# A change to a kernel

A Trainium2 kernel in raw Bass. Each change is traced through the code before it is run; then its result is given, and at the end why.

## The inputs

From the reference program:

~~~python
kernel_name = 'mk_conv_preact_d4_conv_nchw2048_r4_1588b6'
~~~

The reference program's inputs, by name, type and shape:

~~~text
x: float32 [4, 512, 16, 32]
L0_conv_gate_w: float32 [8, 512]
L0_conv_w1: float32 [8, 1024, 512]
L0_conv_w2: float32 [8, 512, 1024]
L0_conv_w3: float32 [8, 1024, 512]
L1_conv_w3: float32 [512, 1, 3]
L1_conv_w7: float32 [512, 1, 7]
L1_conv_w15: float32 [512, 1, 15]
L1_conv_w_mix: float32 [32, 96]
L2_conv_w3: float32 [512, 1, 3]
L2_conv_w7: float32 [512, 1, 7]
L2_conv_w15: float32 [512, 1, 15]
L2_conv_w_mix: float32 [32, 96]
L3_conv_w3: float32 [512, 1, 3]
L3_conv_w7: float32 [512, 1, 7]
L3_conv_w15: float32 [512, 1, 15]
L3_conv_w_mix: float32 [32, 96]
~~~

## The kernel

This version passes the check below. Parts that the changes do not touch are left out, as marked.

~~~python
import concourse.bass as bass
from concourse import mybir
from contextlib import ExitStack
from dataclasses import dataclass
P = 128
BATCH, SEQ, D, F, E = 4, 512, 512, 1024, 8
QUARTERS = SEQ // P
TILES = BATCH * QUARTERS
TOKENS = BATCH * SEQ
TOP_K = 2
KD = D // P
KF = F // P
# ... lines 13 to 15 left out
MAX_BLOCKS = (TOP_K * TOKENS + E * (P - 1)) // P
COLUMNS = MAX_BLOCKS + 3
# ... lines 18 to 27 left out
PAIR = 2
# ... lines 29 to 106 left out
BANKS = 5
# ... lines 108 to 131 left out
        def sem(name):
            return ctx.enter_context(nc.semaphore(name))
# ... lines 134 to 169 left out
def experts_part(nc, block, lasting_ctx, x, gate_wT, w13T, w2T, acc, taps, mixT, filters, lasting):
# ... lines 171 to 179 left out
    with ExitStack() as ctx:
# ... lines 181 to 183 left out
            return ctx.enter_context(nc.psum_tensor(name, shape, f32))
        def sem(name):
            return lasting_ctx.enter_context(nc.semaphore(name))
        front = sb("front", [P, 2 * KD * 2 * F + KD * P], f32r)
        w13_hi, w13_lo = (front[:, n * KD * 2 * F:(n + 1) * KD * 2 * F].rearrange("p (k t n) -> p k t n", k=KD, t=2) for n in range(2))
        xT_hi = front[:, 2 * KD * 2 * F:].rearrange("p (k n) -> p k n", k=KD)
        rows = sb("rows", [P, TILES, D])
        w13_raw = sb("w13_raw", [P, KD, 2, F])
        w2_raw = sb("w2_raw", [P, KF, D])
        w2_hi = sb("w2_hi", [P, KF, D], f32r)
        w2_lo = sb("w2_lo", [P, KF, D], f32r)
        hT_hi = sb("hT_hi", [P, KF, P], f32r)
        hT_lo = sb("hT_lo", [P, KF, P], f32r)
        xT_lo = sb("xT_lo", [P, KD, P], f32r)
        block_row = sb("block_row", [P, D])
        silu = sb("silu", [P, F])
        hidden = sb("hidden", [P, F])
        from_row = sb("from_row", [P, COLUMNS], i32)
        fetch = sb("fetch", [P, 1], i32)
        gate_sb = sb("gate_sb", [P, KD, HD])
        logits_T = sb("logits_T", [P, SEQ])
        pick_expert = sb("pick_expert", [P, E])
        early_w2 = w2_raw[:, :, :].rearrange("p k n -> p (k n)")
        late_rows = rows[:, :, :].rearrange("p i n -> p (i n)")
        filter_sb = late_rows[:, 0:4 * LAGS].rearrange("p (i s n) -> p i s n", i=2, s=2)
        taps_sb = late_rows[:, 4 * LAGS:4 * LAGS + CHUNKS * sum(SCALES)].rearrange("p (c k) -> p c k", c=CHUNKS)
        mix_at = 4 * LAGS + CHUNKS * sum(SCALES)
        mix_sb = late_rows[:, mix_at:mix_at + CHUNKS * 3 * HD].rearrange("p (c s d) -> p c s d", c=CHUNKS, s=3)
        gate_xT = early_w2.rearrange("p (s k n) -> p s k n", s=2, k=KD)
        place = w2_hi[:, :, :].rearrange("p k n -> p (k n)").rearrange("p (j i s) -> p j i s", j=TOP_K, s=P)
        id_block = w2_lo[:, :, :].rearrange("p k n -> p (k n)")[:, 0:TOP_K * TILES * COLUMNS].rearrange(
            "p (j i c) -> p j i c", j=TOP_K, i=TILES)
        at_block = late_rows[:, 0:TOP_K * TILES * COLUMNS].rearrange("p (j i c) -> p j i c", j=TOP_K, i=TILES)
        weight_block = w2_lo[:, :, :].rearrange("p k n -> p (k n)")[:, TOP_K * TILES * COLUMNS:(1 + PARTS_OF_WEIGHT) * TOP_K * TILES * COLUMNS].rearrange(
            "p (j i v c) -> p j i v c", j=TOP_K, i=TILES, v=PARTS_OF_WEIGHT)
        weight_part = sb("weight_part", [P, PARTS_OF_WEIGHT, TOP_K, TILES], f32r)
        pad_row = y_row[:, :]
        row_id = sb("row_id", [P, COLUMNS])
        no_row = sb("no_row", [P, COLUMNS])
        bn = sb("bn", [P, BATCH, QUARTERS, 6])
        mv = sb("mv", [P, BATCH, 2])
        gmv = sb("gmv", [P, BATCH, 2])
        dev = sb("dev", [P, BATCH, 2])
        rstd = sb("rstd", [P, BATCH, 4])
        ids = sb("ids", [P, TILES])
        pad_id = sb("pad_id", [P, 1])
        rev = sb("rev", [P, E])
        thresholds = sb("thresholds", [P, TILES])
        eq, score, pick1, pick2, lg2, mask, slot = (
            hidden[:, n * P:(n + 1) * P].rearrange("p (i e) -> p i e", e=E) for n in range(7))
        both_picks, both_slots = (hidden[:, n * P:(n + 2) * P].rearrange("p (j i e) -> p j i e", j=TOP_K, e=E) for n in (2, 0))
        restart, totals, running = (
            silu[:, n * P:(n + 1) * P].rearrange("p (e i) -> p e i", i=TILES) for n in range(3))
        from_here, ones, slot_row = (silu[:, n * P:(n + 1) * P] for n in range(3, 6))
        best = silu[:, 6 * P:7 * P].rearrange("p (n i) -> p n i", n=8)
        over = silu[:, 7 * P:8 * P].rearrange("p (e n) -> p e n", e=E)
        nblocks = sb("nblocks", [P, 4, E])
        slot_id = sb("slot_id", [P, TOP_K, TILES], i32)
        slot_low = sb("slot_low", [P, TOP_K, TILES])
        slot_base = sb("slot_base", [P, TOP_K, TILES])
        block_row_at = sb("block_row_at", [P, COLUMNS])
        pick_weight = sb("pick_weight", [P, TOP_K, TILES])
        pair_end_ok = lasting.pair_end_ok
        pair_over = sb("pair_over", [1, PAIR, TILES])
        pair_end = sb("pair_end", [1, PAIR])
        xT_ps = ps("xT_ps", [P, 512])
        gate_ps = ps("gate_ps", [P, 2, 512])
        up_ps = ps("up_ps", [P, 2, 512])
# ... lines 252 to 258 stand in the diff
        gate_in = sem("gate_in")
        acc_ready = sem("acc_ready")
        consts = sem("consts")
        pool_step = sem("pool_step")
        d_step = sem("d_step")
        averaged = sem("averaged")
        stat_ps = sem("stat_ps")
        centred = sem("centred")
        rooted = sem("rooted")
        normed = sem("normed")
        gxT_ps = sem("gxT_ps")
        gxT_sb = sem("gxT_sb")
        gate_done = sem("gate_done")
        pick_expert_ok = sem("pick_expert_ok")
        logits_T_ok = sem("logits_T_ok")
        logits = sem("logits")
        ranks = sem("ranks")
        mask_ready = sem("mask_ready")
        gap_ready = sem("gap_ready")
# ... lines 278 to 284 stand in the diff
        route_ok = sem("route_ok")
        fetch_ok = sem("fetch_ok")
        put_ok = sem("put_ok")
        normal_out = sem("normal_out")
        w13_in = [sem(f"w13_in{k}") for k in range(KD)]
        w2_in = [sem(f"w2_in{k}") for k in range(2)]
        w13_hi_ok = sem("w13_hi_ok")
        w2_hi_ok = sem("w2_hi_ok")
        row_in = sem("row_in")
        xT_done = sem("xT_done")
        xT_hi_ok = sem("xT_hi_ok")
        xT_ok = sem("xT_ok")
        silu_ok = sem("silu_ok")
        hidden_ok = sem("hidden_ok")
        hT_done = sem("hT_done")
        hT_hi_ok = sem("hT_hi_ok")
        hT_ok = sem("hT_ok")
        y_ok = sem("y_ok")
        values_ok = sem("values_ok")
        y_free = sem("y_free")
        passed = sem("passed")
        taps_in = sem("taps_in")
        filter_zero = sem("filter_zero")
        product_ok = sem("product_ok")
        filter_hi_ok = sem("filter_hi_ok")
        filter_ok = sem("filter_ok")
        def by_group(q):
            return filters[q, :, q * HD:q * HD + CHUNKS * P // HD * 2 * LAGS].rearrange("r (a n) -> r a n", n=2 * LAGS)
        def load_w13(eng, e, k):
            eng.dma_start(w13_raw[:, k], w13T[bass.ds(e, 1), k].rearrange("o p t n -> (o p) t n"))\
               .then_inc(w13_in[k], 16)
        def load_w2(eng, e, half):
            k = slice(half * KF // 2, (half + 1) * KF // 2)
            eng.dma_start(w2_raw[:, k], w2T[bass.ds(e, 1), :, k].rearrange("o p t n -> (o p) t n"))\
               .then_inc(w2_in[half], 16)
        def all_blocks(eng, new_expert, body, after_first):
            def one_expert(e, first):
                if not isinstance(e, int):
                    new_expert(e, first)
                body(e, first, True)
                after_first(e, first)
                last = last_block_of(eng, table, e)
                with eng.If(last > first):
                    with eng.Fori(first + 1, last + 1) as g:
                        body(e, g, False)
            one_expert(0, 0)
            with eng.Fori(1, E) as e:
                one_expert(e, last_block_of(eng, table, e - 1) + 1)
        @block.sync
        def _(sp):
            for b in range(BATCH):
                sp.dma_start(rows[:, b * QUARTERS:(b + 1) * QUARTERS, 0:D], x_rows[b]).then_inc(x_in[b], 16)
            for k in range(KD):
                load_w13(sp, 0, k)
            for b in range(BATCH):
                sp.wait_ge(normed, b + 1)
                sp.dma_start(normal_rows[b], rows[:, b * QUARTERS:(b + 1) * QUARTERS, 0:D]).then_inc(normal_out, 16)
            sp.wait_ge(normal_out, 16 * BATCH)
            sp.wait_ge(logits, BATCH)
            sp.dma_start(taps_sb, taps).then_inc(taps_in, 16)
            sp.dma_start(mix_sb, mixT).then_inc(taps_in, 16)
            for half in range(2):
                load_w2(sp, 0, half)
            sp.wait_ge(xT_done, 1)
            with sp.Fori(1, E) as e:
                for k in range(KD):
                    sp.wait_ge(w13_ok, (e - 1) * KD + k + 1)
                    if k >= 2:
# ... lines 353 to 364 left out
        def _(pool):
            steps = [0]
            def step(ins):
                steps[0] += 1
                ins.then_inc(pool_step, 1)
                pool.wait_ge(pool_step, steps[0])
# ... lines 371 to 390 left out
            step(nc.gpsimd.iota(ids[:, :].rearrange("p (b q) -> p b q", q=QUARTERS),
                                pattern=[[SEQ, BATCH], [1, QUARTERS]], base=1, channel_multiplier=QUARTERS,
                                allow_small_or_imprecise_dtypes=True))
            step(nc.gpsimd.iota(block_row_at[:, :], pattern=[[P, COLUMNS]], base=0, channel_multiplier=0,
# ... lines 395 to 397 left out
            step(nc.gpsimd.iota(thresholds[:, :], pattern=[[P, TILES]], base=0, channel_multiplier=0,
                                allow_small_or_imprecise_dtypes=True))
            step(nc.gpsimd.memset(thresholds[:, 0:1], -1.0))
            step(nc.gpsimd.iota(slot_row, pattern=[[1, P]], base=0, channel_multiplier=0,
# ... lines 402 to 445 left out
        def _(act):
            act.sem_inc(y_ok, FREE)
            act.dma_start(gate_sb[:, :, :], gate_wT).then_inc(gate_in, 16)
            def root(b):
                act.wait_ge(rooted, 2 * b + 1)
                nc.scalar.activation(rstd[:, b, 1:2], rstd[:, b, 0:1], ACT.Sqrt).then_inc(rooted, 1)
            def copy_gate_xT(b, chunks):
                if b >= 2 and 0 in chunks:
                    act.wait_ge(gate_done, b - 1)
                for k in chunks:
                    act.wait_ge(gxT_ps, KD * b + k + 1)
                    nc.scalar.activation(gate_xT[:, b % 2, k, :], gate_banks[k], ACT.Copy).then_inc(gxT_sb, 1)
            def copy_logits_T(b):
                act.wait_ge(gate_done, b + 1)
                if b:
                    act.wait_ge(logits, b)
                nc.scalar.activation(logits_T[:, :], xT_ps[:, :], ACT.Copy).then_inc(logits_T_ok, 1)
            root(0)
            for b in range(BATCH):
                copy_gate_xT(b, range(KD - 1))
                if b + 1 < BATCH:
                    root(b + 1)
                copy_gate_xT(b, [KD - 1])
                copy_logits_T(b)
            def split_w13(e, g0, chunks=range(KD)):
                for k in chunks:
                    act.wait_ge(w13_in[k], 16 * (e + 1))
                    if not isinstance(e, int):
                        act.wait_ge(up_done, g0 * KD + (k + 1 - KD))
                    nc.scalar.activation(w13_hi[:, k], w13_raw[:, k], ACT.Copy).then_inc(w13_hi_ok, 1)
            split_w13(0, 0, range(2))
            act.wait_ge(gap_ready, 1)
            nc.scalar.activation(best[:, 3, :], best[:, 2, :], ACT.Exp).then_inc(exped, 1)
            def split_w2(e, g0):
                if not isinstance(e, int):
                    act.wait_ge(down_done, g0 + FREE)
                for half in range(2):
                    act.wait_ge(w2_in[half], 16 * (e + 1))
                    k = slice(half * KF // 2, (half + 1) * KF // 2)
                    nc.scalar.activation(w2_hi[:, k], w2_raw[:, k], ACT.Copy).then_inc(w2_hi_ok, 1)
            def after_first(e, g0):
                split_w2(e, g0)
                if not isinstance(e, int):
                    for i in range(2):
                        act.wait_ge(product_ok, e * 2 + (i - 1))
                        nc.scalar.activation(filter_sb[:, i, 0].bitcast(f32r), filter_sb[:, i, 1], ACT.Copy).then_inc(filter_hi_ok, 1)
            def xT_high(g):
                act.wait_ge(xT_done, g + 1)
                nc.scalar.activation(xT_hi[:, :, :].rearrange("p a n -> p (a n)"), xT_ps[:, :], ACT.Copy).then_inc(xT_hi_ok, 1)
            def hT_high(g):
                act.wait_ge(hT_done, g + 1)
                act.wait_ge(down_done, g + FREE)
                nc.scalar.activation(hT_hi[:, :, :], hT_ps[:, :, :], ACT.Copy).then_inc(hT_hi_ok, 1)
            def weigh_y(g):
                act.wait_ge(down_done, g + 1 + FREE)
                act.wait_ge(y_free, g + 1)
                nc.scalar.activation(y_row[:, :], y_ps[:, :], ACT.Copy,
                                     scale=row_value[:, bass.ds(g + 1, 1)]).then_inc(y_ok, 1)
            def body(e, g, first):
                if not isinstance(g, int):
                    with act.If(g > 1):
                        weigh_y(g - 2)
                    hT_high(g - 1)
                act.wait_ge(up_done, KD * (g + 1))
                if not isinstance(g, int):
                    act.wait_ge(hidden_ok, g)
                nc.scalar.activation(silu[:, :].rearrange("p (a n) -> p a n", a=2), gate_ps[:, :, :], ACT.Silu).then_inc(silu_ok, 1)
                xT_high(g + 1)
# ... lines 514 to 519 stand in the diff
                                     lasting.whole[:, None, 0:HD].to_broadcast([P, LAGS // HD, HD]), ACT.Copy, scale=0.0).then_inc(filter_zero, 1)
            act.wait_ge(table_ready, 1)
            xT_high(0)
            all_blocks(act, split_w13, body, after_first)
            g = last_block_of(act, table, E - 1)
            weigh_y(g - 1)
            hT_high(g)
            weigh_y(g)
        @block.vector
        def _(dve):
            steps = [0]
            def step(ins):
                steps[0] += 1
                ins.then_inc(d_step, 1)
                dve.wait_ge(d_step, steps[0])
            def flush():
                dve.wait_ge(d_step, steps[0])
            def count(ins):
                steps[0] += 1
                ins.then_inc(d_step, 1)
            def lane_sums(b, quarters):
                dve.wait_ge(x_in[b], 16)
                for q in quarters:
                    count(nc.vector.bn_stats(bn[:, b, q, :], rows[:, b * QUARTERS + q, 0:D]))
            def lane_averages(b):
                flush()
                nc.vector.bn_aggr(mv[:, b, :], bn[:, b, :, :].rearrange("p q s -> p (q s)")).then_inc(averaged, 1)
            def deviation(b):
                dve.wait_ge(stat_ps, 2 * b + 1)
                step(nc.vector.tensor_copy(gmv[:, b, :], up_ps[:, 0, 2 * b:2 * b + 2]))
                step(nc.vector.tensor_scalar(dev[:, b, 0:1], mv[:, b, 0:1], gmv[:, b, 0:1], None, ALU.subtract))
                nc.vector.tensor_tensor(dev[:, b, 1:2], dev[:, b, 0:1], dev[:, b, 0:1], ALU.mult).then_inc(centred, 1)
            def variance(b):
                dve.wait_ge(stat_ps, 2 * b + 2)
                nc.vector.tensor_scalar(rstd[:, b, 0:1], up_ps[:, 1, b:b + 1], gmv[:, b, 1:2], EPS, ALU.add, ALU.add).then_inc(rooted, 1)
            def normalise(b):
                dve.wait_ge(rooted, 2 * b + 2)
                step(nc.vector.reciprocal(rstd[:, b, 2:3], rstd[:, b, 1:2]))
                r = rows[:, b * QUARTERS:(b + 1) * QUARTERS, 0:D]
                nc.vector.tensor_scalar(r, r, gmv[:, b, 0:1], rstd[:, b, 2:3], ALU.subtract, ALU.mult).then_inc(normed, 1)
            dve.sem_inc(filters_out, FILTERS_FREE)
            early, late = range(QUARTERS // 2), range(QUARTERS // 2, QUARTERS)
            dve.wait_ge(consts, 1)
            nc.vector.tensor_reduce(pick_expert[:, :], ident[:, :].rearrange("p (k e) -> p e k", k=KD)[:, 0:E, :], axis=AX.X, op=ALU.add).then_inc(pick_expert_ok, 1)
            lane_sums(0, early)
            lane_sums(0, late)
            lane_averages(0)
            lane_sums(1, early)
            deviation(0)
            lane_sums(1, late)
            lane_averages(1)
            for b in range(2, BATCH):
                variance(b - 2)
                lane_sums(b, early)
                deviation(b - 1)
                normalise(b - 2)
                lane_sums(b, late)
                lane_averages(b)
            variance(BATCH - 2)
            deviation(BATCH - 1)
            normalise(BATCH - 2)
            variance(BATCH - 1)
            normalise(BATCH - 1)
            dve.wait_ge(consts, 3)
            def pick(source, top, which, onehot, t):
                bc = [P, t.stop - t.start, E]
                step(nc.vector.tensor_reduce(best[:, top, t], source[:, t], axis=AX.X, op=ALU.max))
                step(nc.vector.tensor_tensor(eq[:, t, :], source[:, t], best[:, top, t, None].to_broadcast(bc), ALU.is_equal))
# ... lines 588 to 594 stand in the diff
                pick(lg, 0, 6, pick1, t)
                step(nc.vector.scalar_tensor_tensor(lg2[:, t, :], pick1[:, t, :], LOW, lg[:, t], ALU.mult, ALU.add))
                pick(lg2, 1, 7, pick2, t)
                nc.vector.tensor_tensor(mask[:, t, :], pick1[:, t, :], pick2[:, t, :], ALU.add).then_inc(mask_ready, 1)
            nc.vector.tensor_tensor(best[:, 2, :], best[:, 1, :], best[:, 0, :], ALU.subtract).then_inc(gap_ready, 1)
            def weigh_picks():
                dve.wait_ge(exped, 1)
                step(nc.vector.tensor_scalar(best[:, 4, :], best[:, 3, :], 1.0, None, ALU.add))
                step(nc.vector.reciprocal(best[:, 5, :], best[:, 4, :]))
                step(nc.vector.tensor_tensor(pick_weight[:, 1, :], best[:, 3, :], best[:, 5, :], ALU.mult))
                step(nc.vector.tensor_copy(pick_weight[:, 0, :], best[:, 5, :]))
                step(nc.vector.tensor_copy(weight_part[:, 0], pick_weight[:, :, :]))
                count(nc.vector.tensor_tensor(weight_part[:, 1], pick_weight[:, :, :], weight_part[:, 0].bitcast(f32), ALU.subtract))
            dve.wait_ge(ranks, 2)
            step(nc.vector.tensor_copy(totals[:, :, :], hT_ps[:, 4, :].rearrange("p (i e) -> p e i", e=E)))
            step(nc.vector.tensor_tensor_scan(running[:, :, :].rearrange("p e i -> p (e i)"),
                                              restart[:, :, :].rearrange("p e i -> p (e i)"),
                                              totals[:, :, :].rearrange("p e i -> p (e i)"), 0.0, ALU.mult, ALU.add))
            step(nc.vector.tensor_tensor(over[:, :, :], running[:, :, TILES - 1:TILES].to_broadcast([P, E, TILES]),
                                         thresholds[:, None, :].to_broadcast([P, E, TILES]), ALU.is_gt))
            step(nc.vector.tensor_reduce(nblocks[:, 0, :], over[:, :, :], axis=AX.X, op=ALU.add))
            step(nc.vector.tensor_tensor_scan(nblocks[:, 1, :], ones[:, 0:E], nblocks[:, 0, :], 0.0, ALU.mult, ALU.add))
            step(nc.vector.tensor_tensor(nblocks[:, 2, :], nblocks[:, 1, :], nblocks[:, 0, :], ALU.subtract))
            nc.vector.tensor_scalar(table[0:1, 0:E], nblocks[0:1, 1, :], 1.0, None, ALU.subtract).then_inc(table_ready, 1)
            for b in range(PAIR):
                end = (b + 1) * QUARTERS
                count(nc.vector.tensor_scalar(pair_over[0:1, b, :], thresholds[0:1, :], running[0:1, E - 1, end - 1:end], None, ALU.is_lt))
            step(nc.vector.tensor_scalar(nblocks[:, 3, :], nblocks[:, 2, :], float(P), None, ALU.mult))
            step(nc.vector.tensor_tensor(running[:, :, :], running[:, :, :], nblocks[:, 3, :, None].to_broadcast([P, E, TILES]), ALU.add))
            step(nc.vector.tensor_tensor(slot[:, :, :], running[:, :, :].rearrange("p e i -> p i e"),
                                         hT_ps[:, 0, :].rearrange("p (i e) -> p i e", e=E), ALU.subtract))
            step(nc.vector.tensor_tensor(both_slots, slot[:, None, :, :].to_broadcast([P, TOP_K, TILES, E]), both_picks, ALU.mult))
            step(nc.vector.tensor_reduce(best[:, 6:8, :], both_slots, axis=AX.X, op=ALU.add))
            step(nc.vector.tensor_copy(slot_id[:, :, :], best[:, 6:8, :]))
            step(nc.vector.tensor_scalar(slot_id[:, :, :], slot_id[:, :, :], P - 1, None, ALU.bitwise_and))
            step(nc.vector.tensor_copy(slot_low[:, :, :], slot_id[:, :, :]))
# ... lines 631 to 646 stand in the diff
                                                weight_part[:, v, j, :, None].bitcast(f32).to_broadcast(wide),
                                                ALU.mult).then_inc(weight_block_ok, 1)
            def take_ids():
                dve.wait_ge(ids_done, 1)
                step(nc.vector.tensor_copy(row_id[:, :], hT_ps[:, 1, 0:COLUMNS]))
                step(nc.vector.tensor_scalar(from_row[:, :], row_id[:, :], -1.0, 0.0, ALU.add, ALU.max))
                dve.sem_inc(route_ok, 1)
            def take_targets():
                step(nc.vector.tensor_scalar(no_row[:, :], row_id[:, :], 0.0, None, ALU.is_equal))
                step(nc.vector.tensor_scalar(no_row[:, :], no_row[:, :], pad_id[:, :], None, ALU.mult))
                count(nc.vector.scalar_tensor_tensor(to_row[:, 1:1 + COLUMNS], row_id[:, :], -1.0, no_row[:, :], ALU.add, ALU.add))
            def take_pair_end():
                step(nc.vector.tensor_reduce(pair_end[0:1, :], pair_over[0:1, :, :], axis=AX.X, op=ALU.add))
                step(nc.vector.tensor_scalar(pair_end[0:1, :], pair_end[0:1, :], nblocks[0:1, 2, E - 1:E], None, ALU.add))
                nc.vector.tensor_scalar(table[0:1, E:E + PAIR], pair_end[0:1, :], 1.0, 16.0, ALU.add, ALU.mult).then_inc(pair_end_ok, 1)
            def take_weights():
                dve.wait_ge(values_done, 1)
                step(nc.vector.tensor_copy(row_value[:, 1:1 + COLUMNS], y_ps[:, 0:COLUMNS]))
                nc.vector.tensor_tensor(row_value[:, 1:1 + COLUMNS], row_value[:, 1:1 + COLUMNS],
                                        y_ps[:, COLUMNS:2 * COLUMNS], ALU.add).then_inc(values_ok, 1)
            def split_w13(e, g0, chunks=range(KD)):
                for k in chunks:
                    dve.wait_ge(w13_hi_ok, KD * e + (k + 1))
                    nc.vector.tensor_tensor(w13_lo[:, k], w13_raw[:, k], w13_hi[:, k].bitcast(f32),
                                            ALU.subtract).then_inc(w13_ok, 1)
            def split_w2(e, g0):
                for half in range(2):
                    dve.wait_ge(w2_hi_ok, 2 * e + (half + 1))
                    k = slice(half * KF // 2, (half + 1) * KF // 2)
                    nc.vector.tensor_tensor(w2_lo[:, k], w2_raw[:, k], w2_hi[:, k].bitcast(f32),
                                            ALU.subtract).then_inc(w2_ok, 1)
            def after_first(e, g0):
                if isinstance(e, int):
                    split_w2(e, g0)
                    dve.wait_ge(taps_in, 32)
                    dve.wait_ge(filter_zero, 2)
                    return
                dve.wait_ge(filters_out, e * 128 + (FILTERS_FREE - 128))
                for i in range(2):
                    c = bass.ds(e * 2 + (i - 2), 1)
                    tap = 0
                    for s, k in enumerate(SCALES):
                        at = SCALE_AT[s] + (QUARTERS - 1) * HD
                        last = nc.vector.tensor_tensor(
                            filter_sb[:, i, 1, at:at + k * HD].rearrange("p (k d) -> p k d", d=HD),
                            taps_sb[:, c, tap:tap + k].rearrange("p o k -> p (o k)")[:, :, None].to_broadcast([P, k, HD]),
                            mix_sb[:, c, s, :].to_broadcast([P, k, HD]), ALU.mult)
                        tap += k
                    last.then_inc(product_ok, 1)
                split_w2(e, g0)
                for i in range(2):
                    dve.wait_ge(filter_hi_ok, e * 2 + (i - 1))
                    nc.vector.tensor_tensor(filter_sb[:, i, 1].bitcast(f32r), filter_sb[:, i, 1], filter_sb[:, i, 0],
                                            ALU.subtract).then_inc(filter_ok, 1)
            def xT_low(g):
                dve.wait_ge(xT_hi_ok, g + 1)
                nc.vector.tensor_tensor(xT_lo[:, :, :].rearrange("p a n -> p (a n)"), xT_ps[:, :],
                                        xT_hi[:, :, :].rearrange("p a n -> p (a n)").bitcast(f32), ALU.subtract).then_inc(xT_ok, 1)
            def hT_low(g):
                dve.wait_ge(hT_hi_ok, g + 1)
                nc.vector.tensor_tensor(hT_lo[:, :, :], hT_ps[:, :, :], hT_hi[:, :, :].bitcast(f32),
                                        ALU.subtract).then_inc(hT_ok, 1)
            def body(e, g, first):
                if not isinstance(g, int):
                    hT_low(g - 1)
                dve.wait_ge(silu_ok, g + 1)
                if not isinstance(g, int):
                    dve.wait_ge(hT_done, g)
                nc.vector.tensor_tensor(hidden[:, :].rearrange("p (a n) -> p a n", a=2),
                                        silu[:, :].rearrange("p (a n) -> p a n", a=2), up_ps[:, :, :],
                                        ALU.mult).then_inc(hidden_ok, 1)
                xT_low(g + 1)
                if isinstance(g, int):
                    take_weights()
            take_ids()
            take_targets()
            weigh_picks()
            split_w13(0, 0, [0])
            xT_low(0)
            split_w13(0, 0, [1, 2, 3])
            expand_weights()
            take_pair_end()
            all_blocks(dve, split_w13, body, after_first)
            hT_low(last_block_of(dve, table, E - 1))
        @block.tensor
        def _(pe):
            pe.sem_inc(down_done, FREE)
            pe.wait_ge(pool_step, 5)
            def keep_clock(n):
                pe.wait_ge(w13_in[0], 16)
                for _ in range(n):
                    nc.tensor.matmul(gate_ps[:, 0, :], ident[:, :], w13_raw[:, 0, 0, 0:512], start=True, stop=True)
            def group_means(b):
                pe.wait_ge(averaged, b + 1)
                nc.tensor.matmul(up_ps[:, 0, 2 * b:2 * b + 2], group_mean[:, :], mv[:, b, :], start=True, stop=True).then_inc(stat_ps, 1)
            def group_deviation(b):
                pe.wait_ge(centred, b + 1)
                nc.tensor.matmul(up_ps[:, 1, b:b + 1], group_mean[:, :], dev[:, b, 1:2], start=True, stop=True).then_inc(stat_ps, 1)
            def transpose_batch(b, chunks):
                pe.wait_ge(normed, b + 1)
                for k in chunks:
                    if b:
                        pe.wait_ge(gxT_sb, KD * (b - 1) + k + 1)
                    for q in range(QUARTERS):
                        last = nc.tensor.transpose(gate_banks[k][:, q * P:(q + 1) * P],
                                                   rows[:, b * QUARTERS + q, k * P:(k + 1) * P], ident[:, :])
                    last.then_inc(gxT_ps, 1)
            def gate_product(b, chunks):
                if b and 0 in chunks:
                    pe.wait_ge(logits_T_ok, b)
                for k in chunks:
                    pe.wait_ge(gxT_sb, KD * b + k + 1)
                    last = nc.tensor.matmul(xT_ps[k * HD:(k + 1) * HD, :], gate_sb[:, k, :], gate_xT[:, b % 2, k, :], start=True, stop=True)
                if KD - 1 in chunks:
                    last.then_inc(gate_done, 1)
            def transpose_logits(b):
                pe.wait_ge(logits_T_ok, b + 1)
                pe.wait_ge(pick_expert_ok, 1)
                for q in range(QUARTERS):
                    i = b * QUARTERS + q
                    last = nc.tensor.matmul(logits_bank(b)[:, i * E:(i + 1) * E], logits_T[:, q * P:(q + 1) * P], pick_expert[:, :], start=True, stop=True)
                last.then_inc(logits, 1)
            group_means(0)
            group_deviation(0)
            group_means(1)
            pe.wait_ge(gate_in, 16)
            for b in range(BATCH):
                if b + 1 < BATCH:
                    group_deviation(b + 1)
                transpose_batch(b, range(KD))
                if b + 2 < BATCH:
                    group_means(b + 2)
                if b:
                    transpose_logits(b - 1)
# ... lines 781 to 795 stand in the diff
            def find_weights(j):
                pe.wait_ge(weight_block_ok, PARTS_OF_WEIGHT * (j + 1))
                for i in range(TILES):
                    last = nc.tensor.matmul(y_ps[:, 0:PARTS_OF_WEIGHT * COLUMNS], place[:, j, i, :],
                                            weight_block[:, j, i].rearrange("p v c -> p (v c)"),
                                            start=(j == 0 and i == 0), stop=(j == TOP_K - 1 and i == TILES - 1))
                return last
            def next_rows(g):
                pe.wait_ge(row_in, 16 * (g + 1))
                for k in range(KD):
                    last = nc.tensor.transpose(xT_ps[:, k * P:(k + 1) * P], block_row[:, k * P:(k + 1) * P], ident[:, :])
                last.then_inc(xT_done, 1)
            def down(g, w2_count):
                pe.wait_ge(y_ok, g + FREE)
                pe.wait_ge(w2_ok, w2_count)
                pe.wait_ge(hT_hi_ok, g + 1)
                for k in range(KF):
                    for b in (w2_hi, w2_lo):
                        nc.tensor.matmul(y_ps[:, :], hT_hi[:, k, :], b[:, k, :], start=(k == 0 and b is w2_hi), stop=False)
                pe.wait_ge(hT_ok, g + 1)
                for k in range(KF):
                    last = nc.tensor.matmul(y_ps[:, :], hT_lo[:, k, :], w2_hi[:, k, :], start=False, stop=(k == KF - 1))
                last.then_inc(down_done, 1)
            def body(e, g, first):
                pe.wait_ge(xT_ok, g + 1)
                for k in range(KD):
                    pe.wait_ge(w13_ok, KD * e + (k + 1))
                    for a, b in ((xT_hi, w13_hi), (xT_hi, w13_lo), (xT_lo, w13_hi)):
                        for t, o in ((0, gate_ps), (1, up_ps)):
                            for n in range(2):
                                last = nc.tensor.matmul(o[:, n, :], a[:, k, :], b[:, k, t, n * 512:(n + 1) * 512],
                                                        start=(k == 0 and a is xT_hi and b is w13_hi),
                                                        stop=(k == KD - 1 and a is xT_lo))
                    last.then_inc(up_done, 1)
                next_rows(g + 1)
                if isinstance(g, int):
                    find_weights(0)
                    find_weights(1).then_inc(values_done, 1)
                else:
                    down(g - 1, 2 * e if first else 2 * e + 2)
                pe.wait_ge(hidden_ok, g + 1)
                for k in range(KF):
                    last = nc.tensor.transpose(hT_ps[:, k, :], hidden[:, k * P:(k + 1) * P], ident[:, :])
                last.then_inc(hT_done, 1)
            keep_clock(10)
            find_rows(0)
            keep_clock(2)
            find_rows(1).then_inc(ids_done, 1)
            keep_clock(4)
            pe.wait_ge(table_ready, 1)
            next_rows(0)
            all_blocks(pe, lambda e, g: None, body, lambda e, g: None)
            down(last_block_of(pe, table, E - 1), 2 * E)
def conv_part(nc, block, lasting_ctx, acc, out, filters, lasting):
    f32, f32r = mybir.dt.float32, mybir.dt.float32r
    ALU, ACT, AX = mybir.AluOpType, mybir.ActivationFunctionType, mybir.AxisListType
    ident, group_mean, whole, filters_out, table = lasting.ident, lasting.group_mean, lasting.whole, lasting.filters_out, lasting.table
    acc_rows = acc[0:TOKENS, :].rearrange("(b p q) n -> b p q n", p=P, q=QUARTERS)
    out_rows = out.rearrange("b (p q) h w -> b p q (h w)", q=QUARTERS)
    phase_rows = filters.rearrange("q r n -> (q r) n")
    begin = (QUARTERS - 1) * HD
    filter_rows = phase_rows[:, begin:begin + CHUNKS * P // HD * 2 * LAGS].rearrange("p (j n) -> p j n", n=LAGS)
    with ExitStack() as ctx:
        def sb(name, shape, dt=f32):
            return ctx.enter_context(nc.sbuf_tensor(name, shape, dt))
        def ps(name, shape):
            return ctx.enter_context(nc.psum_tensor(name, shape, f32))
        def sem(name):
            return lasting_ctx.enter_context(nc.semaphore(name))
# ... lines 865 to 921 left out
        def over_spans(t, pair):
            n = SPANS if pair is None else SPANS // 2
            return t[:, spans(pair), None].to_broadcast([P, n, SPAN])
# ... lines 925 to 943 left out
        def _(sp):
            def load_rows(b):
                sp.dma_start(rowed[:, b], acc_rows[b]).then_inc(rows_in[b], 16)
            def load_filters(i):
# ... lines 948 to 950 left out
                for s, j0, n, taken, count in head_runs(h):
                    at, width = (RING_PLACE[h] + taken) * 2 * P, count * P
# ... lines 953 to 955 left out
                for half, m in zip((1, 0), head_shared(h)):
                    s, j, count = head_parts(h)[m]
                    begin = SCALE_AT[s] + count * P
# ... lines 959 to 961 left out
                s, j, count = head_parts(h)[head_single(h)]
                begin = SCALE_AT[s] + count * P
# ... lines 964 to 1031 left out
        def _(act):
# ... lines 1033 to 1035 left out
            def take_stream(i):
                j, pair = PIECES[i]
                act.wait_ge(turned, i + 1)
                nc.scalar.activation(stream[:, j, columns(pair)], turn_ps[i % 2][:, columns(pair)], ACT.Copy).then_inc(streamed, 1)
            def high(l, i):
# ... lines 1041 to 1045 left out
                nc.scalar.activation(split_of(j, 0, pair), by_batch(scaled[n % SCALED][:, columns(pair)], pair), ACT.Copy).then_inc(high_ok, 1)
# ... lines 1047 to 1055 left out
            def place(n):
# ... lines 1057 to 1094 left out
            for n in range((LAYERS - 1) * LAYER_TASKS, LAYERS * LAYER_TASKS):
                place(n)
        @block.vector
        def _(dve):
# ... lines 1099 to 1104 left out
            def lane_centre(b):
# ... lines 1106 to 1111 left out
                nc.vector.tensor_tensor(lane_dev2[:, n:n + 1], lane_dev[:, n:n + 1], lane_dev[:, n:n + 1], ALU.mult).then_inc(lane_step, 1)
# ... lines 1113 to 1127 left out
            def norm_first(i):
# ... lines 1129 to 1133 left out
                nc.vector.tensor_tensor(by_span(scaled[i % SCALED][:, columns(pair)]), by_span(stream[:, j, columns(pair)]),
                                        over_spans(rstd, pair), ALU.mult).then_inc(normed, 1)
            def norm(l, i):
# ... lines 1137 to 1144 left out
                nc.vector.tensor_tensor(t, t, over_spans(rstd, pair), ALU.mult).then_inc(normed, 1)
# ... lines 1146 to 1173 left out
            def stats_begin(l, pair):
# ... lines 1175 to 1179 left out
                nc.vector.tensor_tensor(msq[:, g], mean[:, g], mean[:, g], ALU.mult).then_inc(stat_step, 1)
# ... lines 1181 to 1266 left out
        def _(pe):
# ... lines 1268 to 1274 left out
            def spread_lanes(pair):
                pe.wait_ge(lane_step, LANE_STEPS * (pair + 1))
                for b in batches(pair):
                    at = slice(b * P // SPAN, (b + 1) * P // SPAN)
                    ins = nc.tensor.matmul(stat_ps[:, 0, 1, at], lane_rstd[:, b:b + 1].to_broadcast([P, P]), ident[:, 0:P:SPAN], start=True, stop=True)
# ... lines 1280 to 1307 left out
            def head(n):
# ... lines 1309 to 1315 left out
                place = head_ps[n % BANKS][:, columns(pair)]
                if pair is None:
                    place = place.rearrange("p (a n) -> p a n", a=PAIR)
                at = RING_PLACE[h]
                for u, (s, j, count) in enumerate(head_parts(h)):
# ... lines 1321 to 1323 left out
                    for a in range(count):
                        kernel_hi, kernel_lo = (ring[:, (2 * at + part * count + a) * P:(2 * at + part * count + a + 1) * P]
# ... lines 1326 to 1329 left out
                        nc.tensor.matmul(place, kernel_hi, x_hi, start=(u == 0 and a == 0), stop=False)
                        nc.tensor.matmul(place, kernel_lo, x_hi, start=False, stop=False)
                        if a == 0:
                            pe.wait_ge(low_ok, piece)
                        nc.tensor.matmul(place, kernel_hi, x_lo, start=False, stop=False)
                    at += count
# ... lines 1336 to 1340 left out
                nc.tensor.matmul(place, kernel_hi, x_hi, start=False, stop=False)
                nc.tensor.matmul(place, kernel_lo, x_hi, start=False, stop=False)
                nc.tensor.matmul(place, kernel_hi, x_lo, start=False, stop=False)
# ... lines 1344 to 1348 left out
                nc.tensor.matmul(place, kernel_hi, x_both, start=False, stop=False)
                last = nc.tensor.matmul(place, kernel_lo, x_both, start=False, stop=True)
# ... lines 1351 to 1421 left out
~~~

## The check

Each version is built for the chip and then run in the instruction-level simulator with its race detector on. The run must end, and the outputs must be finite and agree with the reference within bounds. A version can fail by a data race, a semaphore race, a deadlock, NaN or inf, wrong values, a read of memory that it has not written, or a refusal by the build. The simulator fills memory that was never written with NaN and refuses most reads of bytes that still belong to an earlier tile.

## Change 1, to the kernel above

~~~diff
--- before.py
+++ after.py
@@ -252,7 +252,7 @@
         hT_ps = ps("hT_ps", [P, KF, P])
         y_ps = ps("y_ps", [P, 512])
         def logits_bank(b):
-            return up_ps[:, 0, :] if b == BATCH - 1 else y_ps
+            return y_ps if b < 2 else up_ps[:, BATCH - 1 - b, :]
         gate_banks = [gate_ps[:, n, :] for n in range(2)] + [
             hT_ps[:, n * 4:n * 4 + 4, :].rearrange("p k n -> p (k n)") for n in range(2)]
         x_in = [sem(f"x_in{b}") for b in range(BATCH)]
@@ -278,7 +278,9 @@
         exped = sem("exped")
         table_ready = sem("table_ready")
         place_ok = sem("place_ok")
+        at_block_ok = sem("at_block_ok")
         id_block_ok = sem("id_block_ok")
+        first_ids_ok = sem("first_ids_ok")
         weight_block_ok = sem("weight_block_ok")
         ids_done = sem("ids_done")
         values_done = sem("values_done")
@@ -514,6 +516,10 @@
                 if isinstance(g, int):
                     act.wait_ge(values_ok, 1)
             split_w13(0, 0, range(2, KD))
+            act.wait_ge(at_block_ok, 1)
+            act.wait_ge(pool_step, 7)
+            for i in range(TILES):
+                nc.scalar.activation(id_block[:, 0, i, :], at_block[:, 0, i, :], ACT.Copy, scale=ids[:, i:i + 1]).then_inc(first_ids_ok, 1)
             act.wait_ge(normal_out, 16 * BATCH)
             for i in range(2):
                 nc.scalar.activation(filter_sb[:, i, 1].rearrange("p (a d) -> p a d", d=HD),
@@ -588,7 +594,7 @@
                 step(nc.vector.tensor_tensor(score[:, t, :], eq[:, t, :], rev[:, None, :].to_broadcast(bc), ALU.mult))
                 step(nc.vector.tensor_reduce(best[:, which, t], score[:, t, :], axis=AX.X, op=ALU.max))
                 step(nc.vector.tensor_tensor(onehot[:, t], score[:, t, :], best[:, which, t, None].to_broadcast(bc), ALU.is_equal))
-            for first_batch, end_batch in ((0, BATCH - 1), (BATCH - 1, BATCH)):
+            for first_batch, end_batch in ((0, 2), (2, 3), (3, BATCH)):
                 dve.wait_ge(logits, end_batch)
                 t = slice(first_batch * QUARTERS, end_batch * QUARTERS)
                 lg = logits_bank(first_batch)[:, 0:TILES * E].rearrange("p (i e) -> p i e", e=E)
@@ -631,16 +637,24 @@
             step(nc.vector.tensor_tensor(slot_base[:, :, :], best[:, 6:8, :], slot_low[:, :, :], ALU.subtract))
             wide = [P, TILES, COLUMNS]
             dve.wait_ge(normal_out, 16 * BATCH)
-            for j in range(TOP_K):
-                count(nc.vector.tensor_tensor(at_block[:, j], block_row_at[:, None, :].to_broadcast(wide),
-                                              slot_base[:, j, :, None].to_broadcast(wide), ALU.is_equal))
-                nc.vector.tensor_tensor(place[:, j], slot_row[:, None, :].to_broadcast([P, TILES, P]),
-                                        slot_low[:, j, :, None].to_broadcast([P, TILES, P]), ALU.is_equal).then_inc(place_ok, 1)
-                flush()
-                nc.vector.tensor_tensor(id_block[:, j], at_block[:, j], ids[:, :, None].to_broadcast(wide),
-                                        ALU.mult).then_inc(id_block_ok, 1)
+            def block_onehots(j):
+                nc.vector.tensor_tensor(at_block[:, j], block_row_at[:, None, :].to_broadcast(wide),
+                                        slot_base[:, j, :, None].to_broadcast(wide), ALU.is_equal).then_inc(at_block_ok, 1)
+            def slot_onehots(j, tiles):
+                n = len(tiles)
+                nc.vector.tensor_tensor(place[:, j, tiles.start:tiles.stop], slot_row[:, None, :].to_broadcast([P, n, P]),
+                                        slot_low[:, j, tiles.start:tiles.stop, None].to_broadcast([P, n, P]), ALU.is_equal).then_inc(place_ok, 1)
+            block_onehots(0)
+            block_onehots(1)
+            slot_onehots(0, range(TILES))
+            dve.wait_ge(at_block_ok, 2)
+            nc.vector.tensor_tensor(id_block[:, 1], at_block[:, 1], ids[:, :, None].to_broadcast(wide),
+                                    ALU.mult).then_inc(id_block_ok, 1)
+            slot_onehots(1, range(TILES // 2))
+            slot_onehots(1, range(TILES // 2, TILES))
             def expand_weights():
                 flush()
+                dve.wait_ge(at_block_ok, 2)
                 for j in range(TOP_K):
                     for v in range(PARTS_OF_WEIGHT):
                         nc.vector.tensor_tensor(weight_block[:, j, :, v, :], at_block[:, j],
@@ -781,15 +795,19 @@
                 gate_product(b, range(KD))
             transpose_logits(BATCH - 1)
             keep_clock(3)
-            pe.wait_ge(mask_ready, 2)
+            pe.wait_ge(mask_ready, 3)
             pe.wait_ge(consts, 2)
             pe.wait_ge(pool_step, 7)
             nc.tensor.matmul(hT_ps[:, 0, :], from_here, mask[:, :, :].rearrange("p i e -> p (i e)"), start=True, stop=True).then_inc(ranks, 1)
             nc.tensor.matmul(hT_ps[:, 4, :], ones, mask[:, :, :].rearrange("p i e -> p (i e)"), start=True, stop=True).then_inc(ranks, 1)
             def find_rows(j):
-                pe.wait_ge(place_ok, j + 1)
-                pe.wait_ge(id_block_ok, j + 1)
+                if j == 0:
+                    pe.wait_ge(first_ids_ok, TILES)
+                else:
+                    pe.wait_ge(id_block_ok, 1)
                 for i in range(TILES):
+                    if i % (TILES // 2) == 0:
+                        pe.wait_ge(place_ok, j + 1 + (1 if j and i else 0))
                     last = nc.tensor.matmul(hT_ps[:, 1, 0:COLUMNS], place[:, j, i, :], id_block[:, j, i, :],
                                             start=(j == 0 and i == 0), stop=(j == TOP_K - 1 and i == TILES - 1))
                 return last
~~~

### Trace

1. The diff, in order.
 - `logits_bank`: batches 0 and 1 stay in `y_ps`, batch 2 moves to `up_ps[:, 1, :]`, batch 3 stays in `up_ps[:, 0, :]`.
 - New semaphores `at_block_ok` and `first_ids_ok`.
 - ScalarE: two waits and 16 activations that write `id_block[:, 0, i, :]` from `at_block`, scaled by `ids`.
 - VectorE picks: groups (0,2), (2,3), (3,4), giving three increments of `mask_ready`.
 - VectorE one-hots: a counted op and a `flush()` are replaced by `at_block_ok`; `place` is written in three ops; only `id_block[:, 1]` is built here.
 - `expand_weights`: an extra wait.
 - TensorE: `mask_ready` 3, and new waits in `find_rows`.

2. Does batch 2's new bank collide with the statistics? `group_deviation(b)` writes `up_ps[:, 1, b:b + 1]`, and `variance(b)` reads it. At b=3 the tensor loop runs `transpose_batch(3)`, which waits `normed` 4, before `transpose_logits(2)`. `normed` reaches 4 only from `normalise(3)`, which waits `rooted` 8; ScalarE's root for batch 3 waits `rooted` 7, posted by `variance(3)`. So the last statistics read of bank 1 is finished before the logits write columns 64 to 95. The start flag clears bits over that bank only, and no statistic is read afterwards.

3. Do the earlier picks collide with later logits? Group 0 waits `logits` 2 and reads `y_ps`, while TensorE may write batch 2 to `up_ps` bank 1 and batch 3 to bank 0. Group 1 waits 3 and reads bank 1, columns 64 to 95, while batch 3 writes bank 0. Group 2 waits 4 and reads bank 0. `up_ps` is [P, 2, 512] fp32, so each half is a whole 2 KiB bank. The Trainium skill's PSUM page warns that two engines in one bank and quadrant collide even at disjoint columns; here the banks differ. Each read slice `lg[:, t]` lies in columns its own batches wrote. The only printed increment of `logits` is TensorE's, whose matmuls complete in order.

4. Mask and gap: the three mask writes cover tiles 0 to 7, 8 to 11, and 12 to 15. `mask_ready` reaches 3 and TensorE waits 3. `gap_ready` follows all three groups, and each `pick` ends in a waited `step`, so `best` rows 0 and 1 are complete. The next write of `up_ps` bank 1 is `body(0, 0)`, after `xT_ok` 1, which VectorE posts long after its picks.

5. ScalarE's new operands. COLUMNS = (4096 + 1016)//128 + 3 = 42. Each trip reads [P, 42] fp32, writes [P, 42] f32r, and takes a [P, 1] scale, an operand form that `weigh_y` also uses with Copy. The Trainium skill gives ACTIVATE as func(scale * in + bias), so Copy yields one-hot times id, the same product as the removed multiply. Trips i=0, 7 and 15 write columns 0 to 41, 294 to 335 and 630 to 671 of `w2_lo`; VectorE's `id_block[:, 1]` starts at 672. There is no overlap.

6. Who orders `ids`? The line `act.wait_ge(pool_step, 7)` may not cover its iota, since the earlier pool steps are left out. ScalarE also waits `at_block_ok` 1, posted by VectorE after `dve.wait_ge(consts, 3)`. VectorE itself reads `ids` in the unchanged-style multiply, with no other printed pool wait in that path, so `consts` 3 is the ordering for the iotas it uses, `ids` and `block_row_at` among them. ScalarE inherits that order through `at_block_ok`. The ordering does not rest on the number 7, although the pool increments themselves are unprinted.

7. `at_block` production and the removed flush. `block_onehots(0)` and `(1)` raise `at_block_ok` to 1 and 2 from one FIFO engine. ScalarE needs only j=0, so 1 suffices. VectorE waits 2 before multiplying j=1. `slot_base` and `slot_low` come from waited `step`s. `expand_weights` flushes `d_step` for `weight_part` and now waits `at_block_ok` 2, replacing the lost count for `at_block`. The removed flush held nothing else: the earlier `pair_over` counts were covered by following steps.

8. Does ScalarE's filter zeroing overwrite `at_block`? It writes `filter_sb[:, i, 1]`, starting at column LAGS; `at_block` spans 0 to 1343. LAGS is left out. The earlier code had that write unordered against the `at_block` write and against `expand_weights`; because that version is stated to pass its race detector, the ranges must be disjoint. ScalarE's new reads merely precede the zeroing in its own FIFO. Later writes to `filter_sb[:, i, 0]` are also ScalarE's, behind expert 1's `product_ok`.

9. `find_rows` by hand. `place_ok` totals 3: all of j=0, then j=1 tiles 0 to 7, then 8 to 15. For j=0, TensorE waits `first_ids_ok` 16, then `place_ok` 1 at i=0 and 1 again at i=8. For j=1 it waits `id_block_ok` 1, then 2 at i=0 and 3 at i=8. Each matches its producing op. `find_weights` reads `place` after those waits on the same engine. `find_rows(0)` writes `hT_ps` bank 0; VectorE's read of `hT_ps[:, 0, :]` precedes `at_block_ok`, hence `first_ids_ok`.

10. Is there a cycle? ScalarE waits for `at_block_ok`, after it has already posted `exped` and all four `w13_hi_ok`. VectorE reaches `block_onehots` needing `ranks`, `normal_out` and slot steps, none of which need ScalarE's later work. VectorE then waits `ids_done`, which needs TensorE, which needs the 16 activations. `filter_zero` and `xT_high(0)` come after, and their consumers come later still. The chain is acyclic.

11. Reuse of the borrowed weight buffers. `w2_hi` and `w2_lo` are overwritten by the split of expert 0. ScalarE's split follows `body`'s wait on `values_ok`, which follows `values_done` and so every reader of `place`, `id_block` and `weight_block`; VectorE's follows `w2_hi_ok`. New activations finished before `find_rows(0)`.

12. No printed line yields a fault. The riskiest new access is ScalarE's read of `at_block` and `ids`; `act.wait_ge(at_block_ok, 1)` closes it, carrying VectorE's `consts` wait. The forecast is a pass, with the remaining doubt in the left-out pool lines.

Verdict before the run: it passes the check (chance of passing: 88 in 100).

### Result

The version passed the check. It also gave the right result on a Trainium2 chip.

## Why change 1 passed

A near version failed with a data race:

~~~text
PsumBankConflict: PSUM bank conflict (core 0): PE WRITE(y_ps) and the earlier DVE READ(y_ps) both use PSUM bank 7, partitions 0-31, and nothing orders them: the earlier instruction is DVE instruction #47 and engine PE is only synchronized with DVE instructions through #45.
Prior Instruction I-885 : DVE TensorTensor wait:S[d_step]>=29 out=[dt.float32@hidden_set:[[1024, 128], [1, 64]]] in=[dt.float32@y_ps_set:[[512, 128], [1, 64]], dt.float32@silu_set+768:[[1024, 128], [1, 8], [0, 8]]] op=AluOpType.is_equal  update:S[d_step]++1
[cut]
~~~

From that version to this one:

~~~diff
--- before.py
+++ after.py
@@ -253,5 +253,5 @@
         y_ps = ps("y_ps", [P, 512])
         def logits_bank(b):
-            return up_ps[:, 0, :] if b == BATCH - 1 else y_ps
+            return y_ps if b < 2 else up_ps[:, BATCH - 1 - b, :]
         gate_banks = [gate_ps[:, n, :] for n in range(2)] + [
             hT_ps[:, n * 4:n * 4 + 4, :].rearrange("p k n -> p (k n)") for n in range(2)]
~~~

The place most likely to break is the first pick. `for first_batch, end_batch in ((0, 2), (2, 3), (3, BATCH))` starts VectorE reading logits at `logits` 2, while TensorE still has batches 2 and 3 to write. With `return y_ps if b < 2 else up_ps[:, BATCH - 1 - b, :]`, batch 2 goes to `up_ps[:, 1, :]` and batch 3 to `up_ps[:, 0, :]`, so each group reads a bank that no later `transpose_logits` writes.

The near version keeps batch 2 in `y_ps`. Its message names a PE write of `y_ps` against DVE instruction #47, an `is_equal` over 64 columns, which is 8 tiles of 8 experts: the group of batches 0 and 1. Both use PSUM bank 7, and PE is synchronized with DVE only through #45. The write is likely `transpose_logits(2)`, at columns 64 to 95. Disjoint columns do not help: the skill's PSUM page puts the collision at bank and quadrant, and the message states the same for the bank.

Bank 1 of `up_ps` is free by then: `transpose_batch(3)` waits `normed` 4, which follows `variance(3)`, the last statistics read there.

The trace in hindsight. Steps 2 and 3 decided it: the banks of the three groups differ, and the statistics reads of bank 1 end before batch 2's logits arrive. Two steps give a false reason. Step 6 says that VectorE's path to `ids` has no other printed pool wait, but `dve.wait_ge(ranks, 2)` carries TensorE's `pe.wait_ge(pool_step, 7)`, so it is not shown that the order does not rest on 7. Step 8 calls the zeroing unordered against `expand_weights`, but VectorE runs `xT_low(0)` first, which waits `xT_hi_ok` 1, posted by ScalarE after the zeroing; of the two that step 8 names, only the `at_block` writes were unordered against it. Step 6 rests on left-out lines: that `consts` 3 orders the `ids` iota is inferred from VectorE's own read. Step 8 infers disjoint ranges from the earlier pass, since LAGS is not printed. The passing run shows that the race detector finds the reads of `ids` ordered and no conflict with the zeroing, but not which wait orders `ids`; the chip run gave the right result. The near version's conflict is absent here, since `y_ps` receives only batches 0 and 1.

To carry over. When a change lets VectorE read part of a PSUM result before TensorE has written the rest, check that the remaining writes go to another bank or quadrant, or wait for that read, since disjoint columns of one bank and quadrant do not separate them; check also that the new bank's earlier readers are finished.
